# A change to a kernel

A Trainium2 kernel in raw Bass. Each change is traced through the code before it is run; then its result is given, and at the end why.

## The inputs

From the reference program:

~~~python
kernel_name = 'mk_flamingo_gated_d1_seqx_r8_82ab09'
~~~

The reference program's inputs, by name, type and shape:

~~~text
x: float32 [8, 128, 256]
ctx_2048: float32 [8, 128, 256]
g_xattn: float32 [1]
g_ffn: float32 [1]
L0_xattn_Wq: float32 [128, 128]
L0_xattn_bq: float32 [128]
L0_xattn_Wk: float32 [128, 128]
L0_xattn_bk: float32 [128]
L0_xattn_Wv: float32 [128, 128]
L0_xattn_bv: float32 [128]
L0_xattn_Wo: float32 [128, 128]
L0_xattn_bo: float32 [128]
L0_ffn_w_router: float32 [256, 32]
L0_ffn_corr_bias: float32 [32]
L0_ffn_gate_w: float32 [32, 256, 176]
L0_ffn_up_w: float32 [32, 256, 176]
L0_ffn_down_w: float32 [32, 176, 256]
L0_ffn_sh_gate_w: float32 [256, 352]
L0_ffn_sh_up_w: float32 [256, 352]
L0_ffn_sh_down_w: float32 [352, 256]
~~~

## The kernel

This version passes the check below. Parts that the changes do not touch are left out, as marked.

~~~python
from contextlib import ExitStack
import concourse.bass as bass
from concourse import mybir
F32 = mybir.dt.float32
F16 = mybir.dt.float16
I32 = mybir.dt.int32
U32 = mybir.dt.uint32
ALU = mybir.AluOpType
ACT = mybir.ActivationFunctionType
AXX = mybir.AxisListType.X
B, C, T = 8, 128, 256
NH, KC = 16, 8
NG, NJ = 4, 4
NE, M = 32, 176
MH = M // 2
KT = T // 128
GROUPS, TOPG, TOPK = 8, 4, 6
SCALE = float(KC) ** -0.5
# ... lines 19 to 26 stand in the diff
CAP = N + 128
SPARE = NE * CAP
NB = (N * TOPK + NE * 127) // 128
PAY = T + 2 * NE
DUMP = TOPK * N
SPARES = NB - N * TOPK // 128
# ... lines 33 to 46 left out
TURNS = ["A0", "A1", "A2", "WO", "PROJ", "B0", "A3", "B1", "A4", "B2", "XT", "A5", "B3", "KS", "A6", "B4", "A7", "RK",
         "B5", "NMT", "LG", "QS", "B6", "B7"]
POOL_TURNS = ["values", "split", "context", "row", "send0", "send1", "xT", "send2"]
# ... lines 50 to 56 left out
def build(nc, x, ctx_in, g_xattn, g_ffn, Wq, bq, Wk, bk, Wv, bv, Wo, bo, w_router, corr_bias,
          gate_w, up_w, down_w, sh_gate_w, sh_up_w, sh_down_w, out):
    with ExitStack() as stack:
        def sb(name, shape, dt=F32):
            return stack.enter_context(nc.sbuf_tensor(name, shape, dt))
        def sem(name):
            return stack.enter_context(nc.semaphore(name))
        ident = sb("ident", [128, 128])
        zeros = sb("zeros", [128, 128])
        ones = sb("ones", [128, NE])
# ... lines 67 to 70 left out
        wT = sb("wT", [128, 4, 128])
        bias = sb("bias", [128, 4])
        gates = sb("gates", [128, 2])
        tg = sb("tg", [128, 2])
# ... lines 75 to 80 stand in the diff
        ve = sb("ve", [128, B])
        r0 = sb("r0", [128, B])
        r1 = sb("r1", [128, B])
# ... lines 84 to 98 left out
        q2M = wide[:, half_wide:2 * half_wide].bitcast(F16).rearrange("p (b j g t) -> p b j g t", b=2, j=NJ, g=NG)
        vM = sb("vM", [128, 2, KT, NJ, 128])
        nmx = sb("nmx", [128, KT, NJ, NG, 32])
# ... lines 102 to 114 stand in the diff
        pay = sb("pay", [128, 2, PAY])
        pay16 = [pay[:, i, 0:T].bitcast(F16) for i in range(2)]
        xT32 = sb("xT32", [128, KT, 128])
# ... lines 118 to 124 stand in the diff
        em16 = sb("em16", [128, NE], F16)
        emsum = sb("emsum", [128, NE], F16)
        counting = sb("counting", [128, 2 * (NE + 1) + (B + 1) + 8 * NE + B + NE + SPARES], I32)
# ... lines 128 to 134 left out
        slot_base = sb("slot_base", [128, 2])
        dp = sb("dp", [128, 3, NE])
        place = sb("place", [128, 2, TOPK], U32)
        pad_place = sb("pad_place", [128, NE], U32)
        filling = sb("filling", [128, PAY])
# ... lines 140 to 143 left out
        row_of = sb("row_of", [1, 128], I32)
        expert_of = sb("expert_of", [1, 128], I32)
        loads_of = sb("loads_of", [1, 128], I32)
        place_of = sb("place_of", [1, 2 + 128], I32)
        blocks_to = sb("blocks_to", [1, NE], I32)
# ... lines 149 to 157 left out
        six = TOPK * T
# ... lines 159 to 162 left out
        bx = sb("bx", [128, WB, PAY])
# ... lines 164 to 171 left out
        XS = nc.dram_tensor("rows_by_expert", (SPARE + 128 * SPARES, PAY), F32).ap()
# ... lines 173 to 175 left out
        def ring(job):
            s = slot(job)
            return ps[:, 2 * s:2 * s + 2, :].rearrange("p a b -> p (a b)")
        def od(par):
            return ps[:, 6 + par, :]
        filled = [sem(f"ring_filled{s}") for s in range(RING)]
        emptied = [sem(f"ring_emptied{s}") for s in range(RING)]
        consts_in = sem("consts_in")
# ... lines 184 to 207 left out
        o_step = sem("o_step")
        x1_step = sem("x1_step")
        rs_step = sem("rs_step")
        xT_ready = sem("xT_ready")
# ... lines 212 to 217 stand in the diff
        w_lo = sem("w_lo")
        gu_done = sem("gu_done")
# ... lines 220 to 262 left out
        def wait_emptied(eng, job, n):
            eng.wait_ge(emptied[slot(job)], use(job, n) + 1)
        def link(eng, semaphore, base, count):
            done = [0]
            def step(instruction):
                done[0] += 1
                assert done[0] <= count
                instruction.then_inc(semaphore, 1)
                eng.wait_ge(semaphore, base + done[0])
            return step
# ... lines 273 to 311 left out
        def _(sp):
            for i, w in enumerate((Wq, Wk, Wv, Wo)):
                sp.dma_start(wnat[:, i, :], w).then_inc(consts_in, 16)
            for i, v in enumerate((bq, bk, bv, bo)):
                sp.dma_start(bias[:, i:i + 1], v.rearrange("(p a) -> p a", a=1)).then_inc(consts_in, 16)
            sp.dma_start(ctxb[:, 0:B, :], ctx_in.rearrange("b p t -> p b t")).then_inc(ctx_in_s, 16)
            for i, v in enumerate((g_xattn, g_ffn)):
                sp.dma_start(gates[:, i:i + 1], v.partition_broadcast(128)).then_inc(consts_in, 16)
            sp.dma_start(wr[:, :, :], w_router.rearrange("(k p) e -> p k e", p=128)).then_inc(consts_in, 16)
            sp.dma_start(corr[:, :], corr_bias.partition_broadcast(128)).then_inc(consts_in, 16)
# ... lines 322 to 329 left out
            sp.dma_start(spare, filling[:, :].unsqueeze(1).to_broadcast([128, SPARES, PAY])).then_inc(spares_in, 16)
# ... lines 331 to 333 left out
            def period(kind, n):
                if kind >= B:
                    return
                for i in range(4):
                    r = n * 4 + i
                    sp.wait_ge(w_lo, r * 2 + 2)
                    if kind < B - 1:
                        load_expert(i, gate_w[r + RAW], up_w[r + RAW], down_w[r + RAW])
                    elif i < 2:
                        half = slice(i * M, (i + 1) * M)
                        load_expert(i, sh_gate_w[:, half], sh_up_w[:, half], sh_down_w[half, :])
                    if kind > 0 or i > 0:
                        sp.wait_ge(stored, r * 16)
                    sp.dma_start(PACK[r], pk[:, i % 2, :]).then_inc(stored, 16)
# ... lines 348 to 372 left out
            for b in range(0, B, 2):
                sp.wait_ge(out_ready, b + 2)
                sp.dma_start(out[b:b + 2].rearrange("b p t -> p b t"), xs[:, b:b + 2, :]).then_inc(out_done, 16)
            sp.wait_ge(out_done, 16 * (B // 2))
        @block.gpsimd
        def _(pool):
# ... lines 379 to 394 left out
            nc.gpsimd.iota(counting[:, 10 * NE + 3 + B:10 * NE + 3 + 2 * B], pattern=[[TOPK * 128, B]], base=-1,
                           channel_multiplier=TOPK).then_inc(pool_setup, 1)
# ... lines 397 to 399 left out
            def split_low(p):
                pool.wait_ge(split_hi, p + 1)
                nc.gpsimd.tensor_tensor(qkl[:, :, :], qk32[:, :, :], qkh[:, :, :], ALU.subtract).then_inc(split_lo, 1)
# ... lines 403 to 423 left out
            place_ctx(1)
            def fill_row(n, par):
# ... lines 426 to 432 stand in the diff
                nc.gpsimd.tensor_tensor(high, x, no, ALU.add).then_inc(pay_step, 1)
                nc.gpsimd.tensor_tensor(slot_base[:, par:par + 1], first_slot[:, bass.ds(c, 1)], zeros[:, 0:1], ALU.add)\
                    .then_inc(pay_step, 1)
                pool.wait_ge(pay_step, 3 * c + 2)
                nc.gpsimd.tensor_tensor(low, x, high, ALU.subtract).then_inc(pay_step, 1)
            def send(c, par, ks=range(TOPK)):
                if ks[0] == 0:
                    pool.wait_ge(dp_step, DISPATCH_STEPS * (c + 1) + 1)
                    pool.wait_ge(pay_step, 3 * (c + 1))
                    pool.wait_ge(send_tick, c + 1)
                    nc.gpsimd.tensor_tensor(tick[:, 0:1], zeros[:, 0:1], zeros[:, 0:1], ALU.add).then_inc(send_tick, 1)
# ... lines 444 to 449 stand in the diff
                    if job == "context" and has(kind, "PROJ"):
                        wait_filled(pool, "PROJ", n)
                        place_ctx(n + 2)
# ... lines 453 to 462 stand in the diff
                            pool.wait_ge(p_used, 8 * (n - 1))
                        mask_v(par)
                    elif job == "row" and has(kind, "WO"):
                        fill_row(n, par)
                    elif job[0:4] == "send" and has(kind, "RK"):
# ... lines 468 to 474 stand in the diff
                    return
                pool.wait_ge(by_done, b + 1)
# ... lines 477 to 483 left out
        def _(act):
            act.dma_start(xs[:, :, :], x.rearrange("b p t -> p b t")).then_inc(x_in, 16)
            act.wait_ge(consts_in, 16 * 12)
            act.activation(tg[:, :], gates[:, :], ACT.Tanh).then_inc(tanh_done, 1)
            act.wait_ge(tanh_done, 1)
            act.activation(tg_ws[:, :], tg[:, 1:2], ACT.Copy, scale=1.0 / WS).then_inc(tanh_done, 1)
            act.wait_ge(wt_filled, 1)
            act.activation(wT[:, :, :], ring("A0")[:, 0:512].rearrange("p (a b) -> p a b", a=4), ACT.Copy)\
               .then_inc(wt_ready, 1)
            def evacuate_qkv(src, semaphore, each):
                for i in range(2):
                    ins = act.activation(qk32[:, i, :], src[:, i * T:(i + 1) * T], ACT.Identity, bias=bias[:, i:i + 1])
# ... lines 496 to 501 left out
            def stack_k(src, par, semaphore):
                act.activation(kS[:, par, :, :], src.rearrange("p (j t) -> p j t", j=NJ), ACT.Identity,
                               bias=onesrow[:, 0:1]).then_inc(semaphore, 1)
# ... lines 505 to 508 left out
            def exps(u, b, n, kind):
# ... lines 510 to 512 left out
                act.activation(Pb[:, u % NP, :, :], ring(f"B{u}").rearrange("p (g t) -> p g t", g=NG), ACT.Exp,
                               scale=SCALE).then_inc(emptied[slot(f"B{u}")], 1)
            act.wait_ge(proj0_filled, 1)
            evacuate_qkv(ring("A1"), qkv0_ready, True)
            act.wait_ge(qs0_filled, 1)
            act.wait_ge(setup_done, 2)
            stack_q(ring("B0"), 0, stacks0_ready)
            act.wait_ge(ks0_filled, 1)
            stack_k(ring("A0"), 0, stacks0_ready)
# ... lines 522 to 524 left out
            def scale_weights(r, i, kind):
# ... lines 526 to 528 left out
                act.activation(W[:, i % 2, :, 0, :], wraw[:, i, :, :, :].rearrange("p k a m -> p k (a m)"), ACT.Copy,
                               scale=WS).then_inc(w_hi, 1)
                act.activation(D[:, i % 2, :, 0, :], draw[:, i, :, :], ACT.Copy, scale=WS).then_inc(d_hi, 1)
            def keep_tokens(n, kind):
                c = n - 2
                token = ring("XT")[:, 0:256].rearrange("p (k t) -> p k t", k=KT)
                if kind > 2:
                    act.wait_ge(xT_lo, c)
                    wait_filled(act, "LG", n - 1)
                act.activation(xT32[:, :, :], token, ACT.Copy).then_inc(xT_ready, 1)
# ... lines 539 to 545 stand in the diff
                for job in TURNS:
                    if job in PACK_AT[:4 if kind < B else 2 if kind == B else 0]:
                        i = PACK_AT.index(job)
                        scale_weights(n * 4 + i, i, kind)
                    if not has(kind, job):
                        continue
                    if job[0] == "B":
                        exps(int(job[1]), n - 1, n, kind)
                    elif job == "PROJ":
                        wait_filled(act, job, n)
                        act.wait_ge(v_masked, 8 * (n + 1))
                        act.wait_ge(split_lo, n + 1)
                        evacuate_qkv(ring(job), emptied[slot(job)], False)
                    elif job == "XT":
                        wait_filled(act, job, n)
                        keep_tokens(n, kind)
                    elif job == "QS":
                        wait_filled(act, job, n)
                        if kind >= 1:
                            wait_emptied(act, "NMT", n - 1)
                        stack_q(ring(job), 1 - par, emptied[slot(job)])
                    elif job == "KS":
                        wait_filled(act, job, n)
                        if kind >= 1:
                            act.wait_ge(keys_kept, n)
                        stack_k(ring(job), 1 - par, emptied[slot(job)])
                        wait_emptied(act, job, n)
                        if kind >= 1:
                            wait_filled(act, "A7", n - 1)
                        mask_k(1 - par)
                    elif job == "LG":
                        wait_filled(act, job, n)
                        exp_logits(n, kind)
            periods(act, period)
            def high(i, buf, fresh=False):
# ... lines 581 to 585 left out
            for i in range(2 * B):
                buf = i % 2
                if i == 2:
                    wait_filled(act, "XT", B + 1)
                    keep_tokens(B + 1, B + 1)
                if i == 3:
                    wait_filled(act, "LG", B + 1)
# ... lines 593 to 596 left out
                act.activation(sg[:, buf, :], ps[:, GU_BANK[buf], 0:M], ACT.Silu, scale=1.0 / WS).then_inc(silu_done, 1)
# ... lines 598 to 621 left out
            def row(b):
                return entry(mybir.EngineType.Activation, row_of, b, SPARE + 128 * (SPARES - 1))
            def step(b, j, u, given):
                buf = j % 2
                keep_xT(b + 1, 1 - buf)
                if until(b + WB - 1):
                    given["row"] = row(b + WB - 1)
                if until(b):
                    act.wait_ge(bgu_done, b + 1)
                    if isinstance(b, int) and b >= 2:
                        act.wait_ge(bh_done, b - 1)
                    act.activation(bsg[:, buf, :], ps[:, buf, 0:M], ACT.Silu, scale=1.0 / WS).then_inc(bsilu_done, 1)
                if until(b + WB - 1):
                    fetch(b + WB - 1, (j + WB - 1) % WB, given["row"])
                if since(b, 1) and until(b - 1):
                    act.wait_ge(bhT_filled, b)
                    if since(b, 3):
                        act.wait_ge(by_filled, b - 1)
                    act.activation(bhT[:, 1 - buf, 0, :, :], ps[0:MH, 3 - buf, 0:256].rearrange("p (c t) -> p c t", c=2),
                                   ACT.Copy).then_inc(bhT_hi, 1)
            act.wait_ge(sent[0], 16 * TOPK * B // 2)
            act.wait_ge(sent[1], 16 * TOPK * B // 2)
# ... lines 644 to 652 left out
        def _(pe):
# ... lines 654 to 657 left out
            pe.wait_ge(consts_in, 16 * 12)
            pe.wait_ge(pool_setup, 1)
            for i in range(4):
                last = pe.transpose(ring("A0")[:, 128 * i:128 * i + 128], wnat[:, i, :], ident[:, :])
            last.then_inc(wt_filled, 1)
            def project(dst, par, b, semaphore):
                pe.matmul(dst[:, 0:T], wT[:, 0, :], xnb[:, par, :], start=True, stop=True)
                pe.matmul(dst[:, T:2 * T], wT[:, 1, :], ctxb[:, b, :], start=True, stop=True)
                for s in range(KT):
                    last = pe.matmul(dst[:, 512 + 128 * s:640 + 128 * s], ctxv[:, 128 * s:128 * s + 128], wT[:, 2, :],
# ... lines 668 to 677 left out
            pe.wait_ge(wt_ready, 1)
            pe.wait_ge(xn_ready, 1)
# ... lines 680 to 685 stand in the diff
            stack_rows(ring("A0"), 1, ks0_filled)
            pe.wait_ge(stacks0_ready, 2)
            def scores_max(u, n, par):
# ... lines 689 to 691 left out
                for half in range(2):
                    last = pe.matmul(ring(f"A{u}")[:, 512 * half:512 * half + 512],
# ... lines 694 to 697 left out
            def scores_exp(u, n, par):
# ... lines 699 to 702 left out
                for half in range(2):
                    last = pe.matmul(ring(f"B{u}")[:, 512 * half:512 * half + 512],
# ... lines 705 to 708 left out
            def weigh(u, n, kind, par):
                b = n - 1
                sc, J = divmod(u, NJ)
                wait_emptied(pe, f"B{u}", n)
# ... lines 713 to 719 stand in the diff
                              start=(u == 0), stop=(u == 7), skip_group_check=True, tile_position=(0, 32 * g))
                    last = pe.matmul(od(par)[rows, T:2 * T], onesM[:, J, rows], Pb[:, u % NP, g, :],
# ... lines 722 to 732 stand in the diff
            def logits(n):
                pe.wait_ge(xT_ready, n - 1)
                for k in range(KT):
# ... lines 736 to 742 stand in the diff
            def period(kind, n):
                par = kind % 2
                for job in TURNS:
# ... lines 746 to 758 left out
                    elif job == "WO":
                        project_o(n)
                    elif job == "PROJ":
                        pe.wait_ge(xn_ready, n + 2)
                        pe.wait_ge(ctx_placed, 2 * n + 4)
                        project(ring(job), 1 - par, n + 1, filled[s])
                    elif job == "XT":
                        turn_tokens(n)
                    elif job in ("QS", "KS"):
                        pe.wait_ge(split_lo, n + 2)
                        stack_rows(ring(job), int(job == "KS"), filled[s])
                    elif job == "RK":
                        rank(n - 3, ring(job), filled[s])
                    elif job == "LG":
                        logits(n)
                    elif job == "NMT":
                        wait_emptied(pe, "A7", n)
                        for tc in range(KT):
                            for J in range(NJ):
                                last = pe.transpose(ring(job)[:, T * J + 128 * tc:T * J + 128 * tc + 128],
# ... lines 779 to 782 left out
            periods(pe, period)
            def gate_up(i):
                k, par, bank = i // 2, i % 2, GU_BANK[i % 2]
                pe.wait_ge(w_lo, 2 * (NE + par + 1))
                pe.wait_ge(xT_lo, k + 1)
# ... lines 788 to 839 left out
            wait_emptied(pe, "XT", B + 1)
            rank(B - 2, ps[:, RANK_BANK[0], :], rank_filled)
            shared(3)
            wait_emptied(pe, "LG", B + 1)
# ... lines 844 to 856 left out
            def turn_x(b, j):
# ... lines 858 to 861 left out
                for k in range(2 * KT):
                    part = slice(128 * k, 128 * k + 128)
# ... lines 864 to 868 left out
            def step(b, j, u, given):
                buf = j % 2
                if u == 0:
                    given[0] = place_in_ring(b)
                turn_x(b + 1, (j + 1) % WB)
                if until(b):
                    pe.wait_ge(bxT_done, b + 1)
                    n = 0
                    for k in range(KT):
                        for a, w in ((0, 0), (0, 1), (1, 0)):
                            last = pe.matmul(ps[:, buf, 0:2 * M], bxT[:, buf, a, k, :],
                                             ring_w[:, bass.ds(given[u] + (2 * k + w) * 2 * M, 2 * M)],
                                             start=(n == 0), stop=(n == 5))
                            n += 1
                    last.then_inc(bgu_done, 1)
                if u + 1 < given["count"] and until(b + 1):
                    given[u + 1] = place_in_ring(b + 1)
                if u < 2 and since(b, 2):
                    given[u - 2] = place_in_ring(b - 2)
                if since(b, 1) and until(b - 1):
                    pe.wait_ge(bh_done, b)
                    for c in range(2):
                        last = pe.transpose(ps[0:MH, 3 - buf, 128 * c:128 * c + 128],
                                            bh[:, 1 - buf, MH * c:MH * c + MH], ident[:, :])
                    last.then_inc(bhT_filled, 1)
                if since(b, 2) and until(b - 2):
                    pe.wait_ge(bhT_done, b - 1)
                    n = 0
                    for c in range(2):
                        for a, w in ((0, 0), (0, 1), (1, 0)):
                            last = pe.matmul(ps[:, 4 + buf, 0:T], bhT[:, buf, a, c, :],
                                             ring_w[0:MH, bass.ds(given[u - 2] + (WW + (2 * c + w) * T), T)],
                                             start=(n == 0), stop=(n == 5))
                            n += 1
                    last.then_inc(by_filled, 1)
# ... lines 904 to 909 left out
        def _(dve):
# ... lines 911 to 915 left out
            dve.memset(ones[:, :], 1.0).then_inc(memsets, 1)
# ... lines 917 to 921 left out
            dve.memset(delta[:, 0, 0:NE - 1], float(WX)).then_inc(memsets, 1)
            by_slot = delta[:, 0, :].rearrange("p (a b) -> p a b", b=WR)
            dve.wait_ge(memsets, 12)
# ... lines 925 to 930 stand in the diff
            dve.wait_ge(pool_setup, 9)
            dve.tensor_copy(tri16[:, :], tri[:, :])
# ... lines 933 to 935 left out
            dve.tensor_copy(filling[:, T + NE:PAY], dump_row[:, 0:NE])
# ... lines 937 to 942 left out
            dve.tensor_reduce(onesrow[:, :], ob[:, 0:NG], AXX, ALU.max).then_inc(setup_done, 1)
            dve.wait_ge(setup_done, 2)
            dve.wait_ge(x_in, 16)
            for b in range(B):
                dve.bn_stats(st[:, b, :], xs[:, b, :]).then_inc(ln1, 1)
# ... lines 948 to 951 left out
            def inverse_root(step, v, w):
                bits = [a.bitcast(I32) for a in w]
                step(dve.tensor_scalar(bits[1], v.bitcast(I32), 1, None, ALU.logical_shift_right))
                step(dve.tensor_scalar(bits[0], bits[1], -1.0, 1597463007.0, ALU.mult, ALU.add))
                c = 1.0
                for _ in range(3):
                    step(dve.tensor_tensor(w[1], w[0], w[0], ALU.mult))
                    step(dve.tensor_tensor(w[1], w[1], v, ALU.mult))
                    step(dve.scalar_tensor_tensor(out=w[0], in0=w[1], scalar=-3.0 * c * c, in1=w[0], op0=ALU.add,
                                                  op1=ALU.mult))
                    c = -2.0 * c * c * c
                assert c == RSQRT_C
            step = link(dve, ln1, 2 * B, 2 + RSQRT_STEPS)
            step(dve.tensor_scalar(ve[:, :], mv[:, :, 1], EPS, None, ALU.add))
            inverse_root(step, ve[:, :], (r0[:, :], r1[:, :]))
            step(dve.tensor_scalar(rstd[:, :, 0], r0[:, :], 1.0 / RSQRT_C, None, ALU.mult))
            def norm_x(b, par):
                dve.tensor_scalar(xnb[:, par, :], xs[:, b, :], mv[:, b, 0:1], rstd[:, b, 0:1], ALU.subtract, ALU.mult)\
                   .then_inc(xn_ready, 1)
# ... lines 971 to 976 stand in the diff
            def maxima(u, n, kind):
                tc, J = divmod(u, NJ)
# ... lines 979 to 981 left out
                dve.tensor_reduce(nmx[:, tc, J, :, ROW], ring(f"A{u}").rearrange("p (g s) -> p g s", g=NG), AXX,
                                  ALU.max, negate=True).then_inc(emptied[slot(f"A{u}")], 1)
            def stack_maxima(n, par, kind):
# ... lines 985 to 987 left out
                dve.tensor_tensor(q2S[:, :, :], ring("NMT").rearrange("p (j t) -> p j t", j=NJ), qS[:, par, :, :],
# ... lines 989 to 993 left out
            def keep_keys(n, par, kind):
                if kind > 0:
                    wait_filled(dve, "B7", n)
# ... lines 997 to 1077 stand in the diff
                dve.tensor_copy(dp[:, 2, 8:16], dp[:, 1, 0:8])
                step(dve.max(dp[:, 2, 0:8], dp[:, 1, :]))
                step(dve.tensor_scalar(place[:, par, :], dp[:, 2, 0:TOPK], -1.0, None, ALU.add))
                step(dve.tensor_tensor(emsum[:, :], emsum[:, :], em16[:, :], ALU.add))
            def low_weights(r, i):
                par = i % 2
                dve.wait_ge(w_hi, r + 1)
                dve.scalar_tensor_tensor(out=W[:, par, :, 1, :], in0=wraw[:, i, :, :, :].rearrange("p k a m -> p k (a m)"),
                                         scalar=WS, in1=W[:, par, :, 0, :], op0=ALU.mult, op1=ALU.subtract).then_inc(w_lo, 1)
                dve.wait_ge(d_hi, r + 1)
                dve.scalar_tensor_tensor(out=D[:, par, :, 1, :], in0=draw[:, i, :, :], scalar=WS,
                                         in1=D[:, par, :, 0, :], op0=ALU.mult, op1=ALU.subtract).then_inc(w_lo, 1)
            def period(kind, n):
                par = kind % 2
                for job in DVE_TURNS:
# ... lines 1093 to 1102 left out
                    elif job == "residual" and has(kind, "WO"):
                        residual(n)
                    elif job == "norm" and has(kind, "WO"):
                        norm_x1(n, kind)
                    elif job == "places" and has(kind, "RK"):
                        wait_filled(dve, "RK", n)
                        dve.tensor_tensor(dp[:, 0, :], ring("RK")[:, 0:NE], first_row, ALU.add)\
# ... lines 1110 to 1119 left out
                    elif job == "route0" and has(kind, "LG"):
                        wait_emptied(dve, "LG", n)
# ... lines 1122 to 1124 left out
                    elif job == "out" and has(kind, "B7"):
                        if kind > 1:
                            wait_filled(dve, "WO", n)
                        norm_o(n, 1 - par)
            periods(dve, period)
            def low(i, buf):
                dve.wait_ge(hT_hi, i + 1)
                dve.tensor_tensor(hT[:, buf, 1, :, :], ps[0:MH, HT_BANK[buf], 0:256].rearrange("p (c t) -> p c t", c=2),
                                  hT[:, buf, 0, :, :], ALU.subtract).then_inc(hT_lo, 1)
            def add(k):
                dve.wait_ge(y_done, 2 * k + 2)
                dve.scalar_tensor_tensor(out=xs[:, k, :], in0=ps[:, Y_BANK[k % 2], 0:T], scalar=tg_ws[:, 0:1],
                                         in1=xs[:, k, :], op0=ALU.mult, op1=ALU.add).then_inc(acc_done, 1)
            def shared(i):
                if i < 2 * B:
# ... lines 1140 to 1142 left out
                    dve.scalar_tensor_tensor(out=h[:, i % 2, :], in0=ps[:, GU_BANK[i % 2], M:2 * M], scalar=1.0 / WS,
                                             in1=sg[:, i % 2, :], op0=ALU.mult, op1=ALU.mult).then_inc(h_done, 1)
# ... lines 1145 to 1154 left out
            def make_table():
                dve.wait_ge(counts_filled, 1)
                n_e = ps[:, COUNT_BANK, 0:NE]
                step = link(dve, tb_step, 0, TABLE_STEPS)
                step(dve.tensor_tensor(pad_place[:, 0:NE], n_e, pad_row[:, 0:NE], ALU.add))
                step(dve.tensor_tensor(over[:, :, :], n_e.unsqueeze(2).to_broadcast([128, NE, 8]), full, ALU.is_gt))
                step(dve.tensor_reduce(tb[:, 0, :], over[:, :, :], AXX, ALU.add))
                step(dve.tensor_tensor_scan(tb[:, 1, :], ones[:, 0:NE], tb[:, 0, :], zeros[:, 0:1], ALU.mult, ALU.add))
                b = number[:, 0:1]
                step(dve.scalar_tensor_tensor(out=tb[:, 2, :], in0=tb[:, 1, :], scalar=b, in1=ones[:, 0:NE],
                                              op0=ALU.is_le, op1=ALU.mult, accum_out=cols[:, 0:1]))
                step(dve.scalar_tensor_tensor(out=tb[:, 3, :], in0=tb[:, 1, :], scalar=b, in1=tb[:, 0, :],
                                              op0=ALU.is_le, op1=ALU.mult, accum_out=cols[:, 1:2]))
                step(dve.tensor_tensor(cols[:, 2:3], b, cols[:, 1:2], ALU.subtract))
                step(dve.tensor_scalar(cols[:, 3:4], cols[:, 2:3], 128.0, None, ALU.mult))
                step(dve.scalar_tensor_tensor(out=cols[:, 4:5], in0=cols[:, 0:1], scalar=float(CAP), in1=cols[:, 3:4],
                                              op0=ALU.mult, op1=ALU.add))
                step(dve.tensor_scalar(cols[:, 6:7], cols[:, 4:5], float(SPARE + 128 * (SPARES - 1)), None, ALU.min))
                for k in range(2):
                    step(dve.scalar_tensor_tensor(out=tb[:, 2, :], in0=tb[:, 1, :], scalar=b, in1=delta[:, k, :],
                                                  op0=ALU.is_le, op1=ALU.mult, accum_out=cols[:, 7 + k:8 + k]))
# ... lines 1176 to 1179 left out
            norm_x1(B + 1, B + 1)
            shared(1)
# ... lines 1182 to 1192 stand in the diff
            shared(5)
            dve.wait_ge(table_filled, 1)
            row, weights, expert = (ps[0:1, RANK_BANK[1], 128 * k:128 * k + 128] for k in range(3))
            dve.tensor_scalar(loads_of[:, :], expert, 1.0, 16.0, ALU.add, ALU.mult)
# ... lines 1197 to 1201 left out
            def step(b, j, u, given):
                buf = j % 2
                if until(b):
                    expert = entry(mybir.EngineType.DVE, expert_of, b, NE - 1)
                    dve.wait_ge(bsilu_done, b + 1)
                    dve.scalar_tensor_tensor(out=bh[:, buf, :], in0=ps[:, buf, M:2 * M],
                                             scalar=bx[:, j, bass.ds(expert + T, 1)], in1=bsg[:, buf, :],
                                             op0=ALU.mult, op1=ALU.mult).then_inc(bh_done, 1)
                    if since(b, WB):
                        dve.wait_ge(placed[j], (b - j) * (16 // WB))
                    dve.tensor_copy(bid[:, j:j + 1], bx[:, j, bass.ds(expert + (T + NE), 1)]).then_inc(bid_done, 1)
                if since(b, 1) and until(b - 1):
                    dve.wait_ge(bhT_hi, b)
                    dve.tensor_tensor(bhT[:, 1 - buf, 1, :, :], ps[0:MH, 3 - buf, 0:256].rearrange("p (c t) -> p c t", c=2),
                                      bhT[:, 1 - buf, 0, :, :], ALU.subtract).then_inc(bhT_done, 1)
                if since(b, 2) and until(b - 2):
                    dve.wait_ge(by_filled, b)
                    dve.tensor_scalar(by[:, (j - 2) % WB, :], ps[:, 4 + buf, 0:T], 1.0 / WS, None, ALU.mult)\
                       .then_inc(by_done, 1)
            dve.wait_ge(acc_done, B)
            blocks(dve, step)
            for b in range(B):
                picked = parts[b]
                dve.wait_ge(part_in[b], 16)
                step = link(dve, tail_sum, 3 * b, 3)
# ... lines 1227 to 1229 left out
                dve.scalar_tensor_tensor(out=xs[:, b, :], in0=picked[:, 0:T], scalar=tg[:, 1:2], in1=xs[:, b, :],
                                         op0=ALU.mult, op1=ALU.add).then_inc(out_ready, 1)
# ... lines 1232 to 1249 left out
~~~

## The check

Each version is built for the chip and then run in the instruction-level simulator with its race detector on. The run must end, and the outputs must be finite and agree with the reference within bounds. A version can fail by a data race, a semaphore race, a deadlock, NaN or inf, wrong values, a read of memory that it has not written, or a refusal by the build. The simulator fills memory that was never written with NaN and refuses most reads of bytes that still belong to an earlier tile. The race detector takes semaphore waits and drains, with what follows from them, as order. Queue order serves between TensorE's matmuls and transposes, except in the row-tile case below; on another engine it does not order a compute instruction's write after an earlier compute instruction's read, whatever the distance. It also counts as data races, when nothing orders them, two engines on one PSUM bank and 32-partition quadrant, reads included; two matmuls from different row tiles of one tiling mode into one bank and quadrant; and two Pool instructions in which different Q7 cores both read or both write the same 16 partitions, the cores being counted from each operand's start partition. A wait on an engine's compute instruction covers its earlier compute instructions. Most reads of SBUF or PSUM bytes last written under another tensor's name are refused, padding included.

## Change 1, to the kernel above

~~~diff
--- before.py
+++ after.py
@@ -19,8 +19,13 @@
 EPS = 1e-5
 WS = 64.0
 ROW = 3 * KC
-ROUTE_STEPS = 30
+ROUTE_STEPS = (7, 4, 5)
+ROUTED = sum(ROUTE_STEPS)
 RSQRT_STEPS = 11
+ROOT_STEPS = 9
+O_STEPS = 2
+X1_STEPS = 4
+TOP, CHOSEN = 3.3e38, 3.2e38
 RSQRT_C = -2.0 ** 13
 DISPATCH_STEPS = 4
 N = B * C
@@ -75,6 +80,8 @@
         tg_ws = sb("tg_ws", [128, 1])
         wr = sb("wr", [128, KT, NE])
         corr = sb("corr", [128, NE])
+        corr_ws = sb("corr_ws", [128, NE])
+        bias_o = sb("bias_o", [128, 1])
         xs = sb("xs", [128, B, T])
         st = sb("st", [128, B, 6])
         mv = sb("mv", [128, B, 2])
@@ -102,13 +109,11 @@
         Pb = wide[:, 2 * half_wide:].rearrange("p (n g t) -> p n g t", n=NP, g=NG)
         ring_w = wide[:, 0:WR * WX // 2].bitcast(F16)
         rD = sb("rD", [128, T])
-        on = sb("on", [128, T])
         ob = sb("ob", [128, T])
         wo_t = sb("wo_t", [128, T])
         st2 = sb("st2", [128, 6])
-        mv2 = sb("mv2", [128, 2])
         ve2 = sb("ve2", [128, 1])
-        s0 = sb("s0", [128, 1])
+        s0 = sb("s0", [128, 2])
         s1 = sb("s1", [128, 1])
         xc = sb("xc", [128, T])
         xn2 = sb("xn2", [128, T])
@@ -118,7 +123,12 @@
         xT_room = sb("xT", [128, B * KT * 128])
         xT = xT_room[:, :].bitcast(F16).rearrange("p (b k a t) -> p b k a t", b=B, k=KT, a=2)
         el = sb("el", [128, NE])
-        rt = sb("rt", [128, 24, NE])
+        rt = sb("rt", [128, 10, NE])
+        group = sb("group", [128, 2, GROUPS + 8 - TOPG])
+        masked = sb("masked", [128, 2, NE + 8 - TOPK])
+        best8 = sb("best8", [128, 2, 8])
+        sums = sb("sums", [128, GROUPS, 3])
+        unread = sb("unread", [128, 8])
         tri = sb("tri", [128, 128])
         tri16 = sb("tri16", [128, 128], F16)
         ones16 = sb("ones16", [128, 128], F16)
@@ -212,6 +222,7 @@
         xT_lo = sem("xT_lo")
         sig_exp = sem("sig_exp")
         rt_step = sem("rt_step")
+        bias_filled = sem("bias_filled")
         w_in = [sem(f"w_in{i}") for i in range(RAW)]
         w_hi = sem("w_hi")
         d_hi = sem("d_hi")
@@ -426,7 +437,7 @@
                 c = n - 2
                 if not isinstance(n, int) or n > 3:
                     pool.wait_ge(sent[par], (c - par) * (8 * TOPK))
-                pool.wait_ge(rs_step, (RSQRT_STEPS + 1) * (c + 1))
+                pool.wait_ge(rs_step, ROOT_STEPS * (c + 1))
                 no = zeros[:, :].unsqueeze(1).to_broadcast([128, KT, 128])
                 high, low = (pay16[par][:, T * i:T * i + T].rearrange("p (k t) -> p k t", k=KT) for i in range(2))
                 x = xn2[:, :].rearrange("p (k t) -> p k t", k=KT)
@@ -444,6 +455,10 @@
                 for k in ks:
                     nc.gpsimd.indirect_dma_start(XS, bass.IndirectOffsetOnAxis(ap=place[:, par, k:k + 1], axis=0),
                                                  pay[:, par, :], None).then_inc(sent[par], 16)
+            def low_tokens(n):
+                wait_emptied(pool, "XT", n)
+                nc.gpsimd.tensor_tensor(xT[:, n - 2, :, 1, :], xT32[:, :, :], xT[:, n - 2, :, 0, :], ALU.subtract)\
+                    .then_inc(xT_lo, 1)
             def period(kind, n):
                 par = kind % 2
                 for job in POOL_TURNS:
@@ -453,10 +468,7 @@
                     elif job == "split" and has(kind, "PROJ"):
                         split_low(n + 1)
                     elif job == "xT" and has(kind, "XT"):
-                        c = n - 2
-                        wait_emptied(pool, "XT", n)
-                        nc.gpsimd.tensor_tensor(xT[:, c, :, 1, :], xT32[:, :, :], xT[:, c, :, 0, :], ALU.subtract)\
-                            .then_inc(xT_lo, 1)
+                        low_tokens(n)
                     elif job == "values" and 1 <= kind < B:
                         wait_emptied(pool, "PROJ", n - 1)
                         if kind > 1:
@@ -468,7 +480,9 @@
                         k = 2 * int(job[4])
                         send(n - 3, 1 - par, range(k, k + 2))
             periods(pool, period)
-            period(B + 1, B + 1)
+            fill_row(B + 1, (B + 1) % 2)
+            send(B - 2, (B - 2) % 2)
+            low_tokens(B + 1)
             send(B - 1, (B - 1) % 2)
             def place_block(b, j, u, given):
                 if not until(b):
@@ -539,7 +553,7 @@
                 act.activation(xT[:, c, :, 0, :], token, ACT.Copy).then_inc(emptied[slot("XT")], 1)
             def exp_logits(n, kind):
                 if kind > 2:
-                    act.wait_ge(rt_step, ROUTE_STEPS * (n - 3) + 5)
+                    act.wait_ge(rt_step, ROUTED * (n - 3) + 1)
                 act.activation(el[:, :], ring("LG")[:, 0:NE], ACT.Exp, scale=-1.0).then_inc(emptied[slot("LG")], 1)
             def period(kind, n):
                 par = kind % 2
@@ -680,6 +694,7 @@
             pe.wait_ge(ctx_in_s, 16)
             pe.wait_ge(ctx_placed, 2)
             project(ring("A1"), 0, 0, proj0_filled)
+            pe.matmul(od(1)[:, 0:1], wT[:, 3, :], bias[:, 2:3], start=True, stop=True).then_inc(bias_filled, 1)
             pe.wait_ge(split_lo, 1)
             pe.wait_ge(setup_done, 2)
             stack_rows(ring("B0"), 0, qs0_filled)
@@ -713,7 +728,7 @@
                 if u == 0:
                     pe.wait_ge(v_masked, 8 * n)
                     if kind > 2:
-                        pe.wait_ge(o_step, 3 * (b - 1))
+                        pe.wait_ge(o_step, O_STEPS * (b - 1))
                 for g in range(NG):
                     rows = slice(32 * g, 32 * g + 32)
                     pe.matmul(od(par)[rows, 0:T], vM[:, par, sc, J, rows], Pb[:, u % NP, g, :],
@@ -722,11 +737,11 @@
                                      start=False, stop=(u == 7), skip_group_check=True, tile_position=(0, 32 * g))
                 last.then_inc(p_used, 1)
             def project_o(n):
-                pe.wait_ge(o_step, 3 * (n - 1))
+                pe.wait_ge(o_step, O_STEPS * (n - 1))
                 pe.matmul(ring("WO")[:, 0:T], wT[:, 3, :], ob[:, :], start=True, stop=True)\
                   .then_inc(filled[slot("WO")], 1)
             def turn_tokens(n):
-                pe.wait_ge(rs_step, (RSQRT_STEPS + 1) * (n - 1))
+                pe.wait_ge(rs_step, ROOT_STEPS * (n - 1))
                 for k in range(KT):
                     last = pe.transpose(ring("XT")[:, 128 * k:128 * k + 128], xn2[:, 128 * k:128 * k + 128], ident[:, :])
                 last.then_inc(filled[slot("XT")], 1)
@@ -736,7 +751,7 @@
                     last = pe.matmul(ring("LG")[:, 0:NE], xT32[:, k, :], wr[:, k, :], start=(k == 0), stop=(k == KT - 1))
                 last.then_inc(filled[slot("LG")], 1)
             def rank(c, dst, semaphore):
-                pe.wait_ge(rt_step, ROUTE_STEPS * (c + 1))
+                pe.wait_ge(rt_step, ROUTED * (c + 1))
                 pe.matmul(dst[:, 0:NE], tri16[:, :], em16[:, :], start=True, stop=False)
                 pe.wait_ge(dp_step, DISPATCH_STEPS * c + 1)
                 pe.matmul(dst[:, 0:NE], ones16[:, :], emsum[:, :], start=False, stop=True).then_inc(semaphore, 1)
@@ -925,6 +940,8 @@
             dve.memset(by_slot[:, 0:NE // WR - 1, WR - 1], -float(WX * (WR - 1))).then_inc(memsets, 1)
             dve.memset(delta[:, 1, 0:NE - 1], 1.0).then_inc(memsets, 1)
             dve.memset(emsum[:, :], 0.0).then_inc(dp_step, 1)
+            dve.memset(group[:, 0, GROUPS:], TOP)
+            dve.memset(masked[:, 0, NE:], TOP)
             dve.wait_ge(memsets, 14)
             for J in range(NJ):
                 dve.memset(onesM[:, J, :].rearrange("p (g c) -> p g c", c=32)[:, :, KC * J:KC * J + KC], 1.0)
@@ -971,6 +988,9 @@
             def split(p):
                 dve.tensor_copy(qkh[:, :, :], qk32[:, :, :]).then_inc(split_hi, 1)
             norm_x(0, 0)
+            dve.tensor_scalar(corr_ws[:, :], corr[:, :], 1.0 / WS, None, ALU.mult)
+            dve.wait_ge(bias_filled, 1)
+            dve.tensor_scalar(bias_o[:, :], od(1)[:, 0:1], bias[:, 3:4], None, ALU.add)
             dve.wait_ge(pool_zeroed, 3)
             dve.wait_ge(qkv0_ready, 2)
             split(0)
@@ -997,81 +1017,71 @@
                 dve.tensor_copy(kB[:, :, :], kS[:, par, :, :]).then_inc(keys_kept, 1)
             def norm_o(n, par):
                 dve.wait_ge(p_used, 8 * n)
-                step = link(dve, o_step, 3 * (n - 1), 3)
+                step = link(dve, o_step, O_STEPS * (n - 1), O_STEPS)
                 step(dve.reciprocal(rD[:, :], od(par)[:, T:2 * T]))
-                step(dve.tensor_tensor(on[:, :], od(par)[:, 0:T], rD[:, :], ALU.mult))
-                step(dve.tensor_scalar(ob[:, :], on[:, :], bias[:, 2:3], None, ALU.add))
+                step(dve.tensor_tensor(ob[:, :], od(par)[:, 0:T], rD[:, :], ALU.mult))
             def residual(n):
                 c = n - 2
                 wait_filled(dve, "WO", n)
-                step = link(dve, x1_step, 5 * c, 5)
-                dve.tensor_scalar(wo_t[:, :], ring("WO")[:, 0:T], bias[:, 3:4], tg[:, 0:1], ALU.add, ALU.mult)\
+                step = link(dve, x1_step, X1_STEPS * c, X1_STEPS)
+                dve.tensor_scalar(wo_t[:, :], ring("WO")[:, 0:T], bias_o[:, 0:1], tg[:, 0:1], ALU.add, ALU.mult)\
                    .then_inc(emptied[slot("WO")], 1)
                 wait_emptied(dve, "WO", n)
                 step(dve.scalar_tensor_tensor(out=xs[:, c, :], in0=wo_t[:, :], scalar=1.0, in1=xs[:, c, :],
                                               op0=ALU.mult, op1=ALU.add, accum_out=st2[:, 0:1]))
-                step(dve.tensor_scalar(mv2[:, 0:1], st2[:, 0:1], 1.0 / T, None, ALU.mult))
-                step(dve.tensor_scalar(xc[:, :], xs[:, c, :], mv2[:, 0:1], None, ALU.subtract))
+                step(dve.tensor_scalar(xc[:, :], xs[:, c, :], float(T), st2[:, 0:1], ALU.mult, ALU.subtract))
                 step(dve.scalar_tensor_tensor(out=wo_t[:, :], in0=xc[:, :], scalar=1.0, in1=xc[:, :], op0=ALU.mult,
                                               op1=ALU.mult, accum_out=st2[:, 1:2]))
-                step(dve.tensor_scalar(ve2[:, :], st2[:, 1:2], 1.0 / T, EPS, ALU.mult, ALU.add))
+                step(dve.tensor_scalar(ve2[:, :], st2[:, 1:2], 1.0 / T ** 3, EPS, ALU.mult, ALU.add))
             def norm_x1(n, kind):
                 c = n - 2
                 if kind > 2:
                     wait_filled(dve, "XT", n - 1)
                 dve.wait_ge(pay_step, 3 * c)
-                step = link(dve, rs_step, (RSQRT_STEPS + 1) * c, RSQRT_STEPS + 1)
-                inverse_root(step, ve2[:, :], (s0[:, :], s1[:, :]))
-                step(dve.tensor_scalar(xn2[:, :], xc[:, :], s0[:, 0:1], 1.0 / RSQRT_C, ALU.mult, ALU.mult))
+                step = link(dve, rs_step, ROOT_STEPS * c, ROOT_STEPS)
+                step(dve.tensor_scalar(s1[:, :].bitcast(I32), ve2[:, :].bitcast(I32), 1, None, ALU.logical_shift_right))
+                step(dve.tensor_scalar(s0[:, 0:1].bitcast(I32), s1[:, :].bitcast(I32), -1.0, 1597463007.0, ALU.mult,
+                                       ALU.add))
+                scale = 1.0
+                for i in range(3):
+                    root, better = s0[:, i % 2:i % 2 + 1], s0[:, 1 - i % 2:2 - i % 2]
+                    step(dve.tensor_scalar(s1[:, :], root, root, ve2[:, 0:1], ALU.mult, ALU.mult))
+                    step(dve.tensor_scalar(better, s1[:, :], -3.0 * scale * scale, root, ALU.add, ALU.mult))
+                    scale = -2.0 * scale * scale * scale
+                assert scale == RSQRT_C
+                step(dve.tensor_scalar(xn2[:, :], xc[:, :], s0[:, 1:2], 1.0 / (RSQRT_C * T), ALU.mult, ALU.mult))
             def route(part, c, par):
-                step = link(dve, rt_step, c * ROUTE_STEPS + (0, 5, 20)[part], (5, 15, 10)[part])
-                NQ = NE // GROUPS
-                def row(i, w=NE):
-                    return rt[:, i, 0:w]
-                q = row(2).rearrange("p (g q) -> p g q", q=NQ)
-                pair = q.rearrange("p g (a b) -> p g a b", b=2)
-                hi, lo = row(3, 16), row(4, 16)
-                hv, lv = hi.rearrange("p (g a) -> p g a", a=2), lo.rearrange("p (g a) -> p g a", a=2)
-                def best(values, width, count, r):
-                    dve.tensor_copy(row(r + 1, 8), values[:, 0:8])
-                    step(dve.max(row(r, 8), values))
-                    kth = row(r, 8)[:, count - 1:count]
-                    step(dve.tensor_scalar(row(r + 1, width), values, kth, None, ALU.is_gt))
-                    step(dve.tensor_reduce(row(r + 2, 1), row(r + 1, width), AXX, ALU.add))
-                    step(dve.tensor_scalar(row(r + 3, width), values, kth, None, ALU.is_equal))
-                    step(dve.tensor_tensor_scan(row(r + 4, width), ones[:, 0:width], row(r + 3, width), row(r + 2, 1),
-                                                ALU.mult, ALU.add))
-                    step(dve.scalar_tensor_tensor(out=row(r + 5, width), in0=row(r + 4, width), scalar=float(count),
-                                                  in1=row(r + 3, width), op0=ALU.is_le, op1=ALU.mult))
-                    step(dve.tensor_tensor(row(r, width), row(r + 5, width), row(r + 1, width), ALU.add))
-                    return row(r, width)
+                step = link(dve, rt_step, c * ROUTED + sum(ROUTE_STEPS[:part]), ROUTE_STEPS[part])
+                score, choice, barred = rt[:, 1, :], rt[:, 2, :], rt[:, 9, 0:GROUPS]
+                by_groups = masked[:, 0, 0:NE].rearrange("p (g q) -> p g q", g=GROUPS)
+                def choose(values, i):
+                    dve.tensor_copy(unread[:, :], values[:, 0, 0:8])
+                    step(dve.max(best8[:, i, :], values[:, 0, :]))
+                    step(dve.match_replace(values[:, 1, :], best8[:, i, :], values[:, 0, :], CHOSEN))
                 if part == 0:
-                    step(dve.tensor_scalar(row(0), el[:, :], 1.0, None, ALU.add))
-                    step(dve.reciprocal(row(1), row(0)))
-                    step(dve.tensor_tensor(row(2), row(1), corr[:, :], ALU.add))
-                    step(dve.tensor_tensor(hi.rearrange("p (g a) -> p g a", a=2), pair[:, :, :, 0], pair[:, :, :, 1], ALU.max))
-                    step(dve.tensor_tensor(lo.rearrange("p (g a) -> p g a", a=2), pair[:, :, :, 0], pair[:, :, :, 1], ALU.min))
+                    step(dve.tensor_scalar(rt[:, 0, :], el[:, :], 1.0, WS, ALU.add, ALU.mult))
+                    step(dve.reciprocal(score, rt[:, 0, :]))
+                    step(dve.tensor_tensor(choice, score, corr_ws[:, :], ALU.add))
+                    pair = choice.rearrange("p (g a b) -> p g a b", a=2, b=2)
+                    high = rt[:, 3, 0:16].rearrange("p (g a) -> p g a", a=2)
+                    step(dve.tensor_tensor(high, pair[:, :, :, 0], pair[:, :, :, 1], ALU.max))
+                    step(dve.tensor_tensor(sums[:, :, 0:2], pair[:, :, :, 0], pair[:, :, :, 1], ALU.add))
+                    step(dve.tensor_tensor(sums[:, :, 2], high[:, :, 0], high[:, :, 1], ALU.add))
+                    step(dve.tensor_reduce(group[:, 0, 0:GROUPS], sums[:, :, :], AXX, ALU.max))
                 elif part == 1:
-                    step(dve.tensor_tensor(row(5, 8), hv[:, :, 0], hv[:, :, 1], ALU.max))
-                    step(dve.tensor_tensor(row(6, 8), hv[:, :, 0], hv[:, :, 1], ALU.min))
-                    step(dve.tensor_tensor(row(7, 8), lv[:, :, 0], lv[:, :, 1], ALU.max))
-                    step(dve.tensor_tensor(row(8, 8), row(6, 8), row(7, 8), ALU.max))
-                    step(dve.tensor_tensor(row(9, 8), row(5, 8), row(8, 8), ALU.add))
-                    gm = best(row(9, 8), 8, TOPG, 10)
-                    gmb = gm.unsqueeze(2).to_broadcast([128, GROUPS, NQ])
-                    step(dve.tensor_tensor(row(16).rearrange("p (g q) -> p g q", q=NQ), q, gmb, ALU.mult))
-                    step(dve.tensor_scalar(row(9, 8), gm, -1.0, 3.0e38, ALU.add, ALU.mult))
-                    step(dve.tensor_tensor(row(17).rearrange("p (g q) -> p g q", q=NQ),
-                                           row(16).rearrange("p (g q) -> p g q", q=NQ),
-                                           row(9, 8).unsqueeze(2).to_broadcast([128, GROUPS, NQ]), ALU.add))
+                    choose(group, 0)
+                    step(dve.tensor_scalar(barred, group[:, 1, 0:GROUPS], CHOSEN, -3.0e38, ALU.is_lt, ALU.mult))
+                    step(dve.tensor_tensor(by_groups, choice.rearrange("p (g q) -> p g q", g=GROUPS),
+                                           barred.unsqueeze(2).to_broadcast([128, GROUPS, NE // GROUPS]), ALU.add))
                 else:
-                    em = best(row(17), NE, TOPK, 18)
+                    choose(masked, 1)
+                    chosen = masked[:, 1, 0:NE]
+                    step(dve.tensor_scalar(em16[:, :], chosen, CHOSEN, None, ALU.is_equal))
                     dve.wait_ge(pay_step, 3 * c + 3)
-                    step(dve.scalar_tensor_tensor(out=pay[:, par, T:T + NE], in0=em, scalar=1.0 / WS, in1=row(1),
-                                                  op0=ALU.mult, op1=ALU.mult))
-                    step(dve.tensor_tensor_scan(pay[:, par, T + NE:PAY], ones[:, 0:NE], em, slot_base[:, par:par + 1],
-                                                ALU.mult, ALU.add))
-                    step(dve.tensor_copy(em16[:, :], em))
+                    step(dve.scalar_tensor_tensor(out=pay[:, par, T:T + NE], in0=chosen, scalar=CHOSEN, in1=score,
+                                                  op0=ALU.is_equal, op1=ALU.mult))
+                    step(dve.tensor_tensor_scan(pay[:, par, T + NE:PAY], ones[:, 0:NE], em16[:, :],
+                                                slot_base[:, par:par + 1], ALU.mult, ALU.add))
             def dispatch(c, par):
                 step = link(dve, dp_step, DISPATCH_STEPS * c + 1, DISPATCH_STEPS)
                 step(dve.tensor_tensor(dp[:, 1, :], dp[:, 0, :], em16[:, :], ALU.mult))
@@ -1182,11 +1192,12 @@
             route(1, B - 2, (B - 2) % 2)
             route(2, B - 2, (B - 2) % 2)
             shared(2)
+            wait_emptied(dve, "LG", B + 1)
+            route(0, B - 1, (B - 1) % 2)
             last_places(B - 2)
-            wait_emptied(dve, "LG", B + 1)
-            for part in range(3):
-                route(part, B - 1, (B - 1) % 2)
             shared(3)
+            route(1, B - 1, (B - 1) % 2)
+            route(2, B - 1, (B - 1) % 2)
             last_places(B - 1)
             shared(4)
             make_table()
~~~

### Trace

1. The hunks in order.
   - Constants: ROUTE_STEPS becomes (7, 4, 5), ROUTED is 16, and ROOT_STEPS 9, O_STEPS 2, X1_STEPS 4, TOP and CHOSEN are new.
   - Buffers: `corr_ws`, `bias_o`, `group`, `masked`, `best8`, `sums`, `unread` added; `on`, `mv2` gone; `s0` is two wide, `rt` ten rows. Semaphore `bias_filled` is added.
   - Pool: `rs_step` factor changes; `low_tokens` is factored out; the last period becomes direct calls.
   - ACT: the `rt_step` wait in `exp_logits`.
   - PE: one matmul into `od(1)[:, 0:1]` (bank 7); `o_step`, `rs_step`, `rt_step` factors.
   - DVE setup: two memsets, `corr_ws`, a wait, `bias_o`.
   - DVE body: `norm_o`, `residual`, `norm_x1`, `route` rewritten; the tail is reordered.

2. Step counts. Route part 0 has scalar, reciprocal, add, max, add, add, reduce: 7. Part 1 has max, match_replace, barred, masked: 4. Part 2 has max, match_replace, em16, weights, scan: 5. `norm_x1` has 2 + 3·2 + 1 = 9. `residual` has 4 linked steps, `norm_o` 2. For c = 0 `rank` waits for 16, and for c = 7 for 128, which is the total. `exp_logits` at n = 4 waits for 16·1 + 1 = 17, the first step of route 0 for c = 1, the only reader of `el`. The counts agree.

3. Arithmetic of the norm. `xc` is T·x − sum, so its squared sum over T³ is the variance. The root alternates `s0[0]`→`s0[1]`→`s0[0]`→`s0[1]`, so reading `s0[:, 1:2]` is right. The scale runs 1, −2, 16, −8192, which is RSQRT_C. The last factor 1/(RSQRT_C·T) removes the extra T.

4. Does the bias fold hold? Wo applied to (o + bv) plus bo equals Wo applied to o plus (Wo bv + bo). The new matmul has `wT[:, 3, :]` and `bias[:, 2:3]`; DVE adds `bias[:, 3:4]`. PE reads both after `pe.wait_ge(consts_in, 16 * 12)` and `wt_ready`. The values hold.

5. Bank 7: can PE's first `weigh` into `od(1)` meet DVE's read for `bias_o`? DVE reads, then runs `split(0)`, which increments `split_hi`; Pool's `split_low` waits for it and increments `split_lo`; PE does `pe.wait_ge(split_lo, 1)` before any later work. A wait on DVE's instruction covers its earlier ones, so the read is ordered first. Can the new DVE wait deadlock? The matmul needs `xn_ready` 1, given by `norm_x(0, 0)` just before, and the projection that `qkv0_ready` already depends on. It cannot.

6. Selection. `group` is 8 + 4 wide, so the top eight are four TOP entries and four groups; `masked` is 32 + 2, so two TOP entries and six experts. match_replace marks them 3.2e38, below the fp32 maximum. Barred groups get −3e38 plus a small number, finite. The group score is the largest of the two pair sums and the cross sum of pair maxima, which is the sum of the top two. Scaling by 1/64 is exact, so the order of experts stays. `score` already carries 1/WS, so the weights agree.

7. Are the memsets of the TOP tails ordered before `dve.max`? They carry no increment and sit after the fourteenth counted memset. Later `dve.tensor_reduce(onesrow[:, :], ...)` increments `setup_done` and DVE waits for 2; with that wait the earlier DVE instructions are covered.

8. `em16` is now written before the `pay_step` wait. PE's `rank(c−1)` reads it; its last matmul fills RK, and DVE waits for that in "places" or `last_places`. In the tail `last_places(B - 2)` precedes `route(2, B - 1)`. The scan reads `em16` after its own linked step. `unread` is overwritten only after linked waits.

9. Pool tail: `fill_row(9, 1)` has c = 7 and waits for `sent[1]` at 6·48 = 288, three earlier sends of 96. `send(6, 0)` uses the old parity. `low_tokens(9)` now follows all six sends instead of four; both orders already wait for dispatch of c = 6. DVE tail: the LG wait moves before `last_places(B - 2)`; `exp_logits` asks for `rt_step` 16·6 + 1 and not for a dispatch. DVE's `shared(3)` now precedes the last two route parts; the bodies of `shared` are partly left out, but PE issues its own `shared(3)` before `wait_emptied(pe, "LG", B + 1)`.

10. `dve.tensor_scalar(corr_ws[:, :], corr[:, :], 1.0 / WS, None, ALU.mult)`: who orders the load of `corr`? The writer is SP: `sp.dma_start(corr[:, :], corr_bias.partition_broadcast(128)).then_inc(consts_in, 16)`, the twelfth of the DMAs counted by `consts_in` (4 + 4 + 2 + 1 + 1). The new read stands after `norm_x(0, 0)` and before `dve.wait_ge(bias_filled, 1)`. The old read was in `route`, after a wait on the logits, which follow from PE's `consts_in` wait.

11. What has DVE waited for by then? Printed: `memsets` 12 and 14, `pool_setup` 9, `setup_done` 2, `x_in` 16 and its own `ln1`. `x_in` belongs to a DMA issued by ACT before `act.wait_ge(consts_in, 16 * 12)`, so it says nothing of SP's DMAs; the Trainium skill's DMA page says that only the completion semaphore gives the order between DMAs. Lines 911–915, `ones`, 917–921 and the `delta` memset are twelve lines that hold the twelve counted memsets; a `consts_in` wait there seems unlikely. Lines 933–935, 937–942 and 948–951 are left out; a `consts_in` wait in them cannot be excluded, yet the printed DVE setup operands there (`tri`, `dump_row`, `ob`, `xs`) do not come from those constants.

12. Does a later wait help? `bias_filled` comes from PE after its `consts_in` wait and would order the read, but it is issued one line too late; a wait does not order instructions before it. The `bias_o` read of `bias[:, 3:4]` is after it and is covered. In time the load has probably landed, since statistics over eight tiles come first, so values would likely be right while the accesses remain unordered.

13. Ranking: the unordered read of `corr` against SP's DMA stands on every schedule by the printed lines. Nothing else in the counts, values or banks failed. The forecast is a data race between the DMA write of `corr` and the Vector read into `corr_ws`, unless an unprinted setup line waits for `consts_in`.

Verdict before the run: it fails with a data race (chance of passing: 33 in 100).

### Result

The version failed with a data race.

~~~text
RaceCondition: Single-core race (core 0)
READ(corr) without proper synchronization with prior op WRITE(corr) that updates consts_in to 192, but this READ only waited on consts_in >= 0. The prior op is SDMA packets on HWDGE queue of SP (qSPDynamicHW) engines 0,1,2,3,4,5,6,7,8,9,10,11,12,13,14,15 (#12 on engine 0).
Prior Instruction I-64 :  SP DMACopy out=[dt.float32@corr_set:[[32, 128], [1, 32]]] in=[dt.float32@in_L0_ffn_corr_bias_set:[[0, 128], [1, 32]]] queue=qSPDynamicHW mode=Copy oob_is_err=True cce_op=AluOpType.bypass single_packet=False ant_dge_precooked=True  update:S[consts_in]+=16
Current Instruction I-7171 : DVE TensorScalarPtr out=[dt.float32@corr_ws_set:[[32, 128], [1, 32]]] in=[dt.float32@corr_set:[[32, 128], [1, 32]], 0.015625] op0=AluOpType.mult reverse0=False op1=AluOpType.bypass reverse1=False apply_transpose=False is_tensor_scalar_addr=False is_scalar_tensor_tensor=False is_tensor_tensor_scan=False negate_second_output=False 
~~~

## Trying a fix

Steps 10 to 12 found it: DVE's TensorScalarPtr I-7171 reads `corr` for `corr_ws` with `consts_in` >= 0, while SP's DMACopy I-64 brings that semaphore to 192. The repair here places the read behind PE's 192 wait; the existing `bias_filled` wait supplies it, one line lower.

~~~diff
--- before.py
+++ after.py
@@ -989,6 +989,6 @@
                 dve.tensor_copy(qkh[:, :, :], qk32[:, :, :]).then_inc(split_hi, 1)
             norm_x(0, 0)
+            dve.wait_ge(bias_filled, 1)
             dve.tensor_scalar(corr_ws[:, :], corr[:, :], 1.0 / WS, None, ALU.mult)
-            dve.wait_ge(bias_filled, 1)
             dve.tensor_scalar(bias_o[:, :], od(1)[:, 0:1], bias[:, 3:4], None, ALU.add)
             dve.wait_ge(pool_zeroed, 3)
~~~

PE passes `pe.wait_ge(consts_in, 16 * 12)` before the matmul that raises `bias_filled`, so the DVE wait carries all twelve loads and covers both `corr` and `bias[:, 3:4]`. No count or space changes, and the matmul does not need `corr_ws`, so no cycle arises. The first use of `corr_ws` comes after later linked DVE waits. The remaining risk is a second fault hidden in the rewritten routing or the reordered tail, whose neighbours are partly left out. Chance of passing: 80 in 100.

The patched version passed the check.

The run confirms that putting the `corr_ws` line behind the existing `bias_filled` wait orders it after the load of `corr`; the patched version was not run on a chip. The patch cures the fault with no new wait and keeps every part of the change. It gives up only the place of this one instruction ahead of that wait. The `bias_o` read was already covered, and no other place to mend shows in the printed lines.

## Why change 1 failed

The rule is that a read of a DMA's data must be ordered after the DMA, as by its full completion count, waited for by the reading engine or by an engine whose later signal reaches it through one or more waits, and a wait orders nothing issued before it. It comes from the check's race detector, which takes waits and what follows from them as order. Before the change `corr` was first read in `route`, behind logits that PE produced after its own `consts_in` wait; the move to setup lost that cover.

On a chip the same read is unordered. The Trainium skill's DMA page says only the full completion count shows that data has landed. A late load would leave stale bytes in `corr_ws`, which every routing decision uses; whether it would be late is not run.

The trace in hindsight. The trace's forecast was right. Steps 10 to 12 decided it, and their conclusion holds. The count 4 + 4 + 2 + 1 + 1 = 12 gives 192, as the message prints.

Step 11 allowed for a `consts_in` wait in left-out setup lines; the message's "consts_in >= 0" settles that doubt. Step 12's remark that the load "has probably landed" is a guess about time, not run.

Step 9 leaned on unprinted bodies of `shared`; the patched version passed with that tail order unchanged, so the check found nothing there. The counts of step 2 recompute: 7 + 4 + 5 = 16, 2 + 6 + 1 = 9.

To carry over. When a derived constant is computed in an engine's setup from a DMA-loaded tensor formerly read much later, check that this engine has already waited for the load's full completion count, directly or through the signals of other engines, before the new line and not just after it.
